# A change to a kernel

A Trainium2 kernel in raw Bass. Each change is traced through the code before it is run; then its result is given, and at the end why.

## The inputs

From the reference program:

~~~python
kernel_name = 'mk_perceiver_d2_seqx_r4_b8f390'
~~~

The reference program's inputs, by name, type and shape:

~~~text
x: float32 [16, 64, 256]
ctx_1024: float32 [16, 1601, 256]
mask_BxS_ik1: int32 [16, 64]
L0_xattn_Wq: float32 [256, 256]
L0_xattn_bq: float32 [256]
L0_xattn_Wk: float32 [256, 256]
L0_xattn_bk: float32 [256]
L0_xattn_Wv: float32 [256, 256]
L0_xattn_bv: float32 [256]
L0_xattn_Wfc: float32 [256, 256]
L0_xattn_bfc: float32 [256]
L0_attn_W_DQ: float32 [128, 16]
L0_attn_W_UQ: float32 [16, 128]
L0_attn_W_DKV: float32 [256, 16]
L0_attn_W_UKV: float32 [32, 256]
L0_attn_W_QR: float32 [64, 16]
L0_attn_W_KR: float32 [64, 16]
L0_attn_W_O: float32 [16, 16]
L0_attn_q_norm_w: float32 [16]
L0_attn_k_norm_w: float32 [16]
L0_ffn_tile_sigs: float32 [8, 32]
L0_ffn_W: float32 [8, 256, 256]
L0_ffn_b: float32 [8, 256]
L1_xattn_Wq: float32 [256, 256]
L1_xattn_bq: float32 [256]
L1_xattn_Wk: float32 [256, 256]
L1_xattn_bk: float32 [256]
L1_xattn_Wv: float32 [256, 256]
L1_xattn_bv: float32 [256]
L1_attn_W_in: float32 [2056, 256]
L1_attn_conv_w: float32 [512, 1, 4]
L1_attn_conv_b: float32 [512]
L1_attn_A_log: float32 [8, 64]
L1_attn_D: float32 [8]
L1_attn_dt_bias: float32 [8]
L1_attn_W_out: float32 [256, 512]
L1_ffn_gate_w: float32 [64, 256]
L1_ffn_gate_bias: float32 [64]
L1_ffn_We_gate: float32 [64, 256, 128]
L1_ffn_We_up: float32 [64, 256, 128]
L1_ffn_We_down: float32 [64, 128, 256]
L1_ffn_Ws_gate: float32 [256, 128]
L1_ffn_Ws_up: float32 [256, 128]
L1_ffn_Ws_down: float32 [128, 256]
~~~

## The kernel

This version passes the check below. Parts that the changes do not touch are left out, as marked.

~~~python
import math
from contextlib import ExitStack
import numpy as np
import concourse.bass as bass
from concourse import mybir
F32 = mybir.dt.float32
I32 = mybir.dt.int32
BF16 = mybir.dt.bfloat16
ALU = mybir.AluOpType
ACT = mybir.ActivationFunctionType
AX = mybir.AxisListType.X
ds = bass.ds
P = 128
B, S, D = 16, 64, 256
T = B * S
NT = T // P
DH = D // P
NK = 1601
KC = NK // P
# ... lines 20 to 27 left out
E, FE = 64, 128
# ... lines 29 to 32 left out
def bc(ap, axis, n):
    shape = list(ap.shape)
    shape.insert(axis, n)
    return ap.unsqueeze(axis).broadcast_to(shape)
def wait(eng, sem, value):
    if isinstance(value, int) and value <= 0:
        return
    eng.wait_ge(sem, value)
def perceiver(nc, a, out):
    with ExitStack() as ctx:
        def sb(name, shape, dt=F32, own=ctx, side="left"):
            return own.enter_context(nc.sbuf_tensor(name, shape, dt, side=side))
        def sem(name, own=ctx):
            return own.enter_context(nc.semaphore(name))
        ps = ctx.enter_context(nc.psum_tensor("ps", [P, 8, 512], F32))
        xt = sb("xt", [P, NT, D])
        xn = sb("xn", [P, NT, D])
        xnT = sb("xnT", [P, DH, T])
        ident = sb("ident", [P, P])
# ... lines 52 to 58 left out
        y_rows = nc.dram_tensor("y_rows", (P * P + T * 8, D), F32).ap()
        s_x = sem("x_loaded")
# ... lines 61 to 65 left out
        s_tr = sem("ln_tile_transposed")
        s_cp = sem("ln_xnT_copied")
        ln_done, ln_groups = [0], [0]
        def plan_norm(*ends):
            r, g0 = ln_done[0], ln_groups[0]
            ln_done[0] += 1
            ln_groups[0] += len(ends)
            return r, g0, tuple(zip((0,) + ends[:-1], ends))
        def norm_stats(p):
            nc.vector.bn_stats(stats[:, ds(p, 1), :].rearrange("p o x -> p (o x)"), xt[:, ds(p, 1), :].rearrange("p o d -> p (o d)"))
        def norm_moments(dve, plan, g, counted=0):
            a_, b_ = plan[2][g]
            for j in range(max(a_, counted), b_):
                nc.vector.bn_stats(stats[:, j, :], xt[:, j, :])
            dve.drain()
            for j in range(a_, b_):
                nc.vector.bn_aggr(mv[:, j, :], stats[:, j, :])
            dve.drain()
            nc.vector.tensor_scalar_add(vare[:, a_:b_], mv[:, a_:b_, 1], 1e-5).then_inc(s_stat, 1)
        def norm_roots(pool, plan, g):
            a_, b_ = plan[2][g]
            pool.wait_ge(s_stat, plan[1] + g + 1)
            nc.gpsimd.tensor_tensor(rstd[:, a_:b_], vare[:, a_:b_], neghalf[:, 0:b_ - a_], ALU.pow).then_inc(s_rstd, 1)
        def norm_apply(dve, plan, g):
            dve.wait_ge(s_rstd, plan[1] + g + 1)
# ... lines 91 to 110 stand in the diff
            def put(self, name, shape, src, dt=F32):
                t = sb("w_" + name, shape, dt, own=self.own, side=self.side)
                self.loads.append((t[:], src, self.s))
                return t
            def plain(self, name, src, dt=F32):
                return self.put(name, list(a[src].shape), a[src], dt)
            def rows(self, name, src):
                n = a[src].shape[0] // P
                return self.put(name, [P, n, a[src].shape[1]], a[src].rearrange("(h p) e -> p h e", h=n))
            def on_all(self, name, src):
                return self.put(name, [P, a[src].shape[0]], a[src].partition_broadcast(P))
# ... lines 122 to 148 stand in the diff
                          a["ctx_T"][ds(q * 4, 4), :, :].rearrange("x p k -> p x k")).then_inc(s[u], 16)
        def load_rows(eng, q, u, ctxN, s):
            eng.dma_start(ctxN[:, u, :, 0:KC, :].rearrange("p b c d -> p b (c d)"),
                          a["ctx_1024"][ds(q * 2, 2), 0:KC * P, :].rearrange("b (p c) d -> p b (c d)", c=KC)
                          ).then_inc(s[u], 16)
            eng.dma_start(ctxN[0:KR, u, :, KC, :],
                          a["ctx_1024"][ds(q * 2, 2), KC * P:NK, :].rearrange("b p d -> p b d")).then_inc(s[u], 16)
# ... lines 156 to 167 stand in the diff
        s_ex = sem("x_exp_done")
        s_pt = sem("x_probs_transposed")
        s_pca = sem("x_probsT_copied_act")
        s_pcv = sem("x_probsT_copied_dve")
        s_pv = sem("x_pv_done")
# ... lines 173 to 187 stand in the diff
            r = x_done[0]
            p0 = r * NT
# ... lines 190 to 254 stand in the diff
            ssum = own("ssum", [P, 2])
            rsum = own("rsum", [P, 2])
            groups = [(0, 4), (4, 8), (8, 12), (12, 13)]
            with nc.Block(no_gpsimd_drain=True) as block:
                def pe_scores(pe, p, u, q):
                    wait(pe, s_qc, (p + p0) + 1)
                    pe.wait_ge(s_ctxT[u], q * 16 + rt + 16)
                    wait(pe, s_ex, (p + p0))
# ... lines 263 to 268 left out
                    mm.then_inc(s_sc, 1)
                def pe_transposes(pe, p, u):
                    pe.wait_ge(s_ex, (p + p0) + 1)
                    for g, (c0, c1) in enumerate(groups):
                        if g < 2:
                            wait(pe, s_pca if g == 0 else s_pcv, 2 * (p + p0))
                        else:
                            pe.wait_ge(s_pca if g == 2 else s_pcv, 2 * (p + p0) + 1)
                        for c in range(c0, c1):
                            k = P if c < KC else KR
                            src = prob[:, u, c:KC * P:KC] if c < KC else prob[:, u, KC * P:NK]
                            mm = pe.transpose(ps[0:k, 4 + g % 2, (c - c0) * P:(c - c0 + 1) * P], src, ident[:])
                        mm.then_inc(s_pt, 1)
                def pe_pv(pe, p, u, q):
                    pe.wait_ge(s_pca, 2 * (p + p0) + 2)
                    pe.wait_ge(s_pcv, 2 * (p + p0) + 2)
                    pe.wait_ge(s_ctx[u], q * 32 + rr + 32)
                    wait(pe, s_un, (p + p0))
                    if not (isinstance(p, int) and p < 2):
                        pe.wait_ge(s_res, p + p0 - 1)
# ... lines 289 to 291 left out
                            mm = pe.matmul(ps[64 * b:64 * b + 64, 6, 0:D], pT[0:k, u, c, 64 * b:64 * b + 64],
                                           ctxN[0:k, u, b, c, :], start=c == 0, stop=c == NC_ - 1)
                    mm.then_inc(s_pv, 1)
# ... lines 295 to 350 stand in the diff
                    step(2, 0, 1, 0)
                    with pe.Fori(1, NT // 2 - 1) as i:
# ... lines 353 to 359 stand in the diff
                    norm_turn(pe, following, 0, 2)
# ... lines 361 to 367 stand in the diff
                    if prep:
                        prep.values(pe)
                    norm_turn(pe, following, 4, 6)
                    if prep:
                        prep.scores(pe)
                    norm_turn(pe, following, 6, NT)
                def vec_max(dve, p, u):
                    dve.wait_ge(s_sc, (p + p0) + 1)
# ... lines 376 to 379 left out
                    nc.vector.tensor_tensor(nb[:, u:u + 1], rowc[:, ds(p, 1)], en[:, u:u + 1], ALU.subtract).then_inc(s_mx, 1)
                def copy_group(eng, op, p, u, g, s):
                    c0, c1 = groups[g]
                    eng.wait_ge(s_pt, 4 * (p + p0) + g + 1)
                    if not (isinstance(p, int) and p < 2):
                        wait(eng, s_pv, (p + p0) - 1)
# ... lines 386 to 388 left out
                def vec_norm(dve, p, u):
                    dve.wait_ge(s_pv, (p + p0) + 1)
                    if not (isinstance(p, int) and p < 2):
                        wait(dve, s_ut, (p + p0) - 1)
# ... lines 393 to 395 left out
                def vec_residual(dve, p):
                    dve.wait_ge(s_omm, p + p0 + 1)
# ... lines 398 to 403 stand in the diff
                        nc.vector.memset(neghalf[:], -0.5)
# ... lines 405 to 437 stand in the diff
                        step(i * 2 + 2, 0)
                    if prep:
                        prep.constants(dve)
# ... lines 441 to 452 left out
                def act_exp(act, p, u):
                    act.wait_ge(s_mx, (p + p0) + 1)
                    if not (isinstance(p, int) and p < 2):
                        wait(act, s_pt, 4 * (p + p0) - 4)
                        wait(act, s_un, (p + p0) - 1)
                    nc.scalar.activation(prob[:, u, :], ps[:, 0:4, :].rearrange("p a n -> p (a n)")[:, 0:NK], ACT.Exp,
                                         bias=nb[:, u:u + 1], scale=1.0 / 16, accum_out=ssum[:, u:u + 1]).then_inc(s_ex, 1)
# ... lines 460 to 500 stand in the diff
                    norm_copies(act, following, 6, NT)
                @block.gpsimd
# ... lines 503 to 521 stand in the diff
                    norm_roots(pool, following, 1)
                @block.sync
                def _(sp):
                    def step(p, u, last=False):
                        if not last:
                            sp.wait_ge(s_sc, (p + p0) + 1)
                            load_columns(sp, p + 2, u, ctxT, s_ctxT)
                        if not (isinstance(p, int) and p < 1):
                            sp.wait_ge(s_pv, (p + p0))
# ... lines 531 to 540 left out
        def weights_latent(st):
            W = Weights(st, sem("latent_weights_loaded"))
# ... lines 543 to 553 left out
        def latent_preparation(w, st, sem):
# ... lines 555 to 663 left out
        def latent_and_ffn(w, prep, x1, sem):
# ... lines 665 to 675 left out
            def latent_attention():
                st = ExitStack()
                own = lambda name, shape, dt=F32: sb("la_" + name, shape, dt, own=st)
                HT = T // 2
# ... lines 680 to 850 left out
                with nc.Block(no_gpsimd_drain=True) as block:
# ... lines 852 to 861 left out
                    def _(pe):
                        def scores(j):
# ... lines 864 to 873 left out
                            mm.then_inc(s_sc, 1)
# ... lines 875 to 902 left out
                    def _(dve):
                        def soft(j):
                            u = j % 2
                            dve.wait_ge(s_sc, j + 1)
# ... lines 907 to 912 left out
                        def norm(j):
# ... lines 914 to 919 left out
                            nc.vector.tensor_tensor(av[:, u, :, :], o[:, :, 0:HD0], bc(rden[:, u, :], 2, HD0), ALU.mult).then_inc(s_nm, 1)
# ... lines 921 to 936 left out
                    def _(act):
                        for j in range(NT):
# ... lines 939 to 944 left out
                            for g in range(2):
                                act.wait_ge(s_pt, 2 * j + g + 1)
                                nc.scalar.copy(pT[:, u, 4 * g:4 * g + 4, :],
# ... lines 948 to 954 stand in the diff
                yo = sb("ffn_rows", [P, 4, 2, D], F32, own=st)
                yt = xn
                s_wd = sem("ffn_weights_placed_dve")
                s_wa = sem("ffn_weights_placed_act")
                s_wp = sem("ffn_weights_placed_pool")
                s_mm = sem("ffn_product")
                s_bias = sem("ffn_bias_added")
                s_yo = [sem("ffn_rows_copied_act"), sem("ffn_rows_copied_dve")]
# ... lines 963 to 968 left out
                with nc.Block(no_gpsimd_drain=True) as block:
                    def digits_of(eng, u):
                        return eng.value_load(choice[0:1, u // 2:u // 2 + 1], min_val=0, max_val=8 ** 8 - 1)
                    def place(eng, op, u, digits, which, s):
                        wait(eng, s_mm, u - RING + 1)
                        for g in which:
                            t = (digits >> (3 * (4 * (u % 2) + g))) & 7
                            op(wp[:, u % RING, g, :, :], wf[:, ds(t * DH, DH), :]).then_inc(s, 1)
# ... lines 977 to 991 left out
                    def _(pool):
                        pool.wait_ge(s_fw, n_fw)
                        for u in range(0, 16, 2):
# ... lines 995 to 997 left out
                            nc.gpsimd.tensor_tensor(xt[:, u // 2, :], xt[:, u // 2, :], fbias[:], ALU.add).then_inc(s_bias, 1)
                    @block.tensor
                    def _(pe):
                        pe.matmul(ps[:, 7, 0:D], sel[:].rearrange("t b s -> t (b s)"), fb[:], start=True, stop=True).then_inc(s_fb, 1)
                        for u in range(16):
                            pe.wait_ge(s_wd, 2 * u + 2)
                            pe.wait_ge(s_wa, sum(len(by_act(x)) for x in range(u + 1)))
                            pe.wait_ge(s_wp, sum(len(by_pool(x)) for x in range(u + 1)))
                            for h in range(DH):
                                for g in range(4):
                                    s0 = (4 * u + g) % (S // 2)
# ... lines 1009 to 1014 stand in the diff
                            act.wait_ge(s_yo[0], 2 * q + 2)
                            act.wait_ge(s_yo[1], 2 * q + 2)
# ... lines 1017 to 1021 left out
                        for u in range(16):
# ... lines 1023 to 1025 left out
                            if u in (4, 8):
                                take(act, nc.scalar.copy, u // 2 - 2, s_yo[0])
                            if u == 10:
                                move(0)
# ... lines 1030 to 1035 stand in the diff
                        dve.wait_ge(s_fb, 1)
                        nc.vector.tensor_copy(fbias[:], ps[:, 7, 0:D]).then_inc(s_fbc, 1)
                        for u in range(16):
                            if u % 2 == 0:
                                digits = digits_of(dve, u)
                            place(dve, nc.vector.tensor_copy, u, digits, (0, 2), s_wd)
                            if u in (6, 10):
# ... lines 1043 to 1058 stand in the diff
                     cw=W.plain("cw", "L1_attn_conv"), cb=W.plain("cb", "L1_attn_conv_b"), al=W.plain("al", "L1_attn_A_log"),
                     dcol=W.put("dcol", [P, CI], a["L1_attn_D2"][0].partition_broadcast(P)),
                     dcol2=W.put("dcol2", [P, CI], a["L1_attn_D2"][1].partition_broadcast(P)),
                     dtb=W.on_all("dtb", "L1_attn_dt_bias"), c_sel=W.plain("c_sel", "c_segments"), c_lvl=W.plain("c_lvl", "c_levels"))
            w["loaded"], w["loads"] = W.s, 16 * len(W.loads)
            return w, W.loads
        def state_space(w, w_moe, sync_first):
            st = ExitStack()
# ... lines 1067 to 1069 left out
            s_w, n_w = w["loaded"], w["loads"]
# ... lines 1071 to 1082 left out
            PC = 4 * S
# ... lines 1084 to 1109 left out
            s_sc = sem("ss_segments_copied")
# ... lines 1111 to 1525 left out
        def experts(w):
# ... lines 1527 to 1564 left out
            tiles = own("tiles", [P, E])
# ... lines 1566 to 1875 left out
            with nc.Block(no_gpsimd_drain=True) as block:
# ... lines 1877 to 2026 left out
                def _(sp):
# ... lines 2028 to 2037 left out
                    first = whole_fours(sp)
                    second = halves_fours(sp)
# ... lines 2040 to 2056 left out
            with nc.Block(no_gpsimd_drain=True) as block:
                @block.sync
                def _(sp):
# ... lines 2060 to 2062 left out
                    for j in range(NT):
                        src = y_rows[P * P + j * 8 * P:P * P + (j + 1) * 8 * P, :].rearrange("(p k) d -> p (k d)", k=8)
                        if j < NT - 1:
                            sp.dma_start(yg[:, j, :], src).then_inc(s_yg[j], 16)
                        else:
                            sp.dma_start(yg[:, j, 0:4 * D], src[:, 0:4 * D]).then_inc(s_yg[j], 16)
                            sp.dma_start(yg[:, j, 4 * D:8 * D], src[:, 4 * D:8 * D]).then_inc(s_yl2, 16)
# ... lines 2070 to 2081 left out
                def _(act):
                    for j in range(1, NT, 2):
                        for k in range(8):
                            ins = nc.scalar.activation(diag[:, j // 2, k, :], ident[:], ACT.Copy, scale=w8[:, j, k:k + 1])
                        ins.then_inc(s_dg, 1)
                    for j in range(NT):
                        act.wait_ge(s_ya, j + 1)
                        act.dma_start(out.rearrange("(j b) s d -> j (b s) d", b=2)[j], xt[:, j, :]).then_inc(s_out, 16)
                    act.wait_ge(s_out, 16 * NT)
                @block.vector
                def _(dve):
                    for j in range(NT):
                        if j % 2 == 0:
                            dve.wait_ge(s_yg[j], 16)
                            y = yg[:, j, :].rearrange("p (k d) -> p k d", k=8)
                            for k in range(8):
                                ins = nc.vector.scalar_tensor_tensor(xt[:, j, :], y[:, k, :], w8[:, j, k:k + 1], xt[:, j, :], ALU.mult, ALU.add)
                                dve.drain()
                        else:
                            dve.wait_ge(s_ws, j // 2 + 1)
                            ins = nc.vector.tensor_tensor(xt[:, j, :], xt[:, j, :], ps[:, j // 2, 0:D], ALU.add)
                        ins.then_inc(s_ya, 1)
            st.close()
        lat = ExitStack()
        w_la, loads_la = weights_latent(lat)
        used, signals = [], ExitStack()
        def passing(name):
            used.append(signals.enter_context(nc.semaphore(name)))
            return used[-1]
# ... lines 2111 to 2121 stand in the diff
            load_columns(sp, 1, 1, bufs0[1], s_ctxT)
            load_rows(sp, 1, 1, bufs0[0], s_ctx)
        cross_attention("x0", w_x0, True, bufs0, x0_first, lambda sp: issue(sp, loads_la), prep)
        x0.close()
        x1 = ExitStack()
        def x1_memory():
            bufs1 = context_buffers("x1", x1)
            w_x1, loads_x1 = weights_x1(x1)
            def first(sp):
                issue(sp, loads_x1)
                load_columns(sp, 0, 0, bufs1[1], s_ctxT)
                load_rows(sp, 0, 0, bufs1[0], s_ctx)
            def second(sp):
# ... lines 2135 to 2141 stand in the diff
        def x1_second(sp):
# ... lines 2143 to 2149 stand in the diff
        w_moe, loads_moe = weights_moe(moe)
        state_space(w_mix, w_moe, lambda sp: issue(sp, loads_moe))
        mix.close()
        experts(w_moe)
        moe.close()
def _constants():
# ... lines 2156 to 2168 left out
    for l in range(LV):
        w = 32 >> l
        mid = tc // (2 * w) * 2 * w + w - 1
        right = tc > mid
# ... lines 2173 to 2243 left out
~~~

## The check

Each version is built for the chip and then run in the instruction-level simulator with its race detector on. The run must end, and the outputs must be finite and agree with the reference within bounds. A version can fail by a data race, a semaphore race, a deadlock, NaN or inf, wrong values, a read of memory that it has not written, or a refusal by the build. The simulator fills memory that was never written with NaN and refuses most reads of bytes that still belong to an earlier tile.

## Change 1, to the kernel above

~~~diff
--- before.py
+++ after.py
@@ -91,20 +91,22 @@
             for j in range(*plan[2][g]):
                 nc.vector.tensor_scalar(xn[:, j, :], xt[:, j, :], mv[:, j, 0:1], rstd[:, j:j + 1],
                                         ALU.subtract, ALU.mult).then_inc(s_xn, 1)
-        def norm_turn(pe, plan, j0, j1):
+        def norm_turn(pe, plan, j0, j1, place=None):
             r = plan[0]
             for j in range(j0, j1):
                 pe.wait_ge(s_xn, r * NT + j + 1)
-                wait(pe, s_cp, r * NT + j - 3 if j > 3 else 0)
+                wait(pe, s_cp, r * NT + j - 3 if j > 3 and not place else 0)
+                bank, col = place(j) if place else (j % 4, 0)
                 for h in range(DH):
-                    mm = pe.transpose(ps[:, j % 4, h * P:(h + 1) * P], xn[:, j, h * P:(h + 1) * P], ident[:])
+                    mm = pe.transpose(ps[:, bank, col + h * P:col + (h + 1) * P], xn[:, j, h * P:(h + 1) * P], ident[:])
                 mm.then_inc(s_tr, 1)
-        def norm_copies(act, plan, j0, j1):
+        def norm_copies(act, plan, j0, j1, place=None):
             r = plan[0]
             for j in range(j0, j1):
-                act.wait_ge(s_tr, r * NT + j + 1)
+                act.wait_ge(s_tr, r * NT + (j | 1 if place else j) + 1)
+                bank, col = place(j) if place else (j % 4, 0)
                 nc.scalar.copy(xnT[:, :, j * P:(j + 1) * P],
-                               ps[:, j % 4, 0:D].rearrange("p (h t) -> p h t", h=DH)).then_inc(s_cp, 1)
+                               ps[:, bank, col:col + D].rearrange("p (h t) -> p h t", h=DH)).then_inc(s_cp, 1)
         class Weights:
             def __init__(self, own, s, side="left"):
                 self.own, self.s, self.loads, self.side = own, s, [], side
@@ -122,27 +124,75 @@
         def issue(eng, loads):
             for dst, src, s in loads:
                 eng.dma_start(dst, src).then_inc(s, 16)
+        def joined_weights(l, w, r, banks, st, side):
+            wq, wk, bq, bk = (w[k] for k in ("wq", "wk", "bq", "bk"))
+            b_turn, b_joined, b_small = banks
+            class joined:
+                turned = sb(l + "turned", [P, DH, D], own=st, side=side)
+                small = sb(l + "joined_biases", [P, D + 3], own=st, side=side)
+                def pe_turn(pe, src, bank):
+                    for h in range(DH):
+                        for g in range(DH):
+                            mm = pe.transpose(ps[:, bank, g * D + h * P:g * D + (h + 1) * P], src[:, h, g * P:(g + 1) * P], ident[:])
+                    mm.then_inc(s_wt, 1)
+                def pe_join(pe, right, bank):
+                    for h in range(DH):
+                        for g in range(DH):
+                            mm = pe.matmul(ps[:, bank, h * D:(h + 1) * D], joined.turned[:, g, h * P:(h + 1) * P], right[:, g, :],
+                                           start=g == 0, stop=g == DH - 1)
+                    mm.then_inc(s_wp, 1)
+                def pe_queries(pe):
+                    pe.wait_ge(w["loaded"], w["loads"])
+                    joined.pe_turn(pe, wq, b_turn)
+                    for e in range(DH):
+                        for g in range(DH):
+                            pe.matmul(ps[:, b_small, D + 1 + e:D + 2 + e], wk[:, g, e * P:(e + 1) * P], bq[:, g:g + 1],
+                                      start=g == 0, stop=g == DH - 1)
+                    pe.wait_ge(s_wf, 2 * r + 1)
+                    joined.pe_join(pe, wk, b_joined)
+                def pe_constants(pe):
+                    for g in range(DH):
+                        pe.matmul(ps[:, b_small, 0:D], bk[:, g:g + 1].broadcast_to([P, P]), joined.turned[:, g, :],
+                                  start=g == 0, stop=g == DH - 1)
+                    for g in range(DH):
+                        mm = pe.matmul(ps[:, b_small, D:D + 1], bq[:, g:g + 1].broadcast_to([P, P]), bk[:, g:g + 1],
+                                       start=g == 0, stop=g == DH - 1)
+                    mm.then_inc(s_wp, 1)
+                def act_queries(act):
+                    act.wait_ge(s_wt, 2 * r + 1)
+                    nc.scalar.copy(joined.turned[:].rearrange("p h d -> p (h d)"), ps[:, b_turn, :]).then_inc(s_wf, 1)
+                    act.wait_ge(s_wp, 4 * r + 1)
+                    nc.scalar.copy(joined.small[:, D + 1:D + 3], ps[:, b_small, D + 1:D + 3])
+                    nc.scalar.copy(wq[:].rearrange("p h d -> p (h d)"), ps[:, b_joined, :]).then_inc(s_wc, 1)
+                def act_constants(act):
+                    act.wait_ge(s_wp, 4 * r + 2)
+                    nc.scalar.copy(joined.small[:, 0:D + 1], ps[:, b_small, 0:D + 1]).then_inc(s_wc, 1)
+            return joined
         def weights_x0(st):
             W = Weights(st, sem("x0_query_weights_loaded"))
             W2 = Weights(st, sem("x0_weights_loaded"))
-            w = dict(wq=W.rows("x0_wqT", "L0_xattn_WqT"), bq=W.plain("x0_bq", "L0_xattn_bq"),
-                     wk=W.rows("x0_wk", "L0_xattn_Wk"), bk=W.plain("x0_bk", "L0_xattn_bk"),
-                     maski=W.put("maski", [P, T], a["mask_BxS_ik1"].rearrange("b s -> (b s)").partition_broadcast(P), I32),
-                     maskci=W.plain("maskci", "mask_col", I32),
+            W1 = Weights(st, sem("x0_masks_loaded"))
+            w = dict(wq=W.rows("x0_wqT", "L0_xattn_WqT"), wk=W.rows("x0_wk", "L0_xattn_Wk"),
+                     bq=W.plain("x0_bq", "L0_xattn_bq"), bk=W.plain("x0_bk", "L0_xattn_bk"),
+                     maskci=W1.plain("maskci", "mask_col", I32),
+                     maski=W1.put("maski", [P, T], a["mask_BxS_ik1"].rearrange("b s -> (b s)").partition_broadcast(P), I32),
                      wv=W2.rows("x0_wvT", "L0_xattn_WvT"), wfc=W2.rows("x0_wfcT", "L0_xattn_WfcT"),
                      bv=W2.plain("x0_bv", "L0_xattn_bv"), bout=W2.on_all("x0_bfc", "L0_xattn_bfc"))
             w["maskf"] = w["maski"][:].bitcast(F32)
             w["maskcf"] = w["maskci"][:].bitcast(F32)
             w["negc"] = sb("negc", [P, NT], own=st)
             w["loaded"], w["loads"] = W.s, 16 * len(W.loads)
+            w["loaded1"], w["loads1"] = W1.s, 16 * len(W1.loads)
             w["loaded2"], w["loads2"] = W2.s, 16 * len(W2.loads)
-            return w, W.loads, W2.loads
+            w["joined"] = joined_weights("x0", w, 0, (4, 5, 6), st, "left")
+            return w, W.loads, W1.loads, W2.loads
         def weights_x1(st):
             W = Weights(st, sem("x1_weights_loaded"), "right")
             w = dict(wq=W.rows("x1_wq", "L1_xattn_Wq"), wk=W.rows("x1_wkT", "L1_xattn_WkT"), wv=W.rows("x1_wv", "L1_xattn_Wv"),
                      bq=W.plain("x1_bq", "L1_xattn_bq"), bk=W.plain("x1_bk", "L1_xattn_bk"), bv=None,
                      bout=W.on_all("x1_bv", "L1_xattn_bv"))
             w["loaded"], w["loads"] = w["loaded2"], w["loads2"] = W.s, 16 * len(W.loads)
+            w["joined"] = joined_weights("x1", w, 1, (0, 1, 2), st, "right")
             return w, W.loads
         def load_columns(eng, q, u, ctxT, s):
             eng.dma_start(ctxT[:, u, :, :, :].rearrange("p b h k -> p (b h) k"),
@@ -156,12 +206,13 @@
         s_ctx = [sem(f"ctx_rows_loaded{u}") for u in range(2)]
         s_ctxT = [sem(f"ctx_cols_loaded{u}") for u in range(2)]
         x_done = [0]
-        s_qmm = sem("x_q_product")
-        s_q = sem("x_q_ready")
+        s_wt = sem("x_weight_turned")
+        s_wf = sem("x_weight_copied")
+        s_wp = sem("x_weight_product")
+        s_wc = sem("x_joined_weight_ready")
+        s_bo = sem("x0_out_bias_ready")
         s_q2mm = sem("x_qk_product")
-        s_qb = sem("x_q_dot_bk")
         s_q2 = sem("x_qk_ready")
-        s_rc = sem("x_constants_ready")
         s_qc = sem("x_qcur_ready")
         s_sc = sem("x_scores_done")
         s_mx = sem("x_max_taken")
@@ -173,15 +224,13 @@
         s_un = sem("x_u_normalised")
         s_ut = sem("x_u_transposed")
         s_uc = sem("x_uT_copied")
-        s_vmm = sem("x_v_product")
-        s_v = sem("x_v_ready")
         s_omm = sem("x_out_product")
         s_res = sem("x_residual_added")
         s_bias = sem("x_out_bias_added")
         def context_buffers(l, own):
             return (sb(l + "ctxN", [P, 2, 2, NC_, D], own=own, side="right"),
                     sb(l + "ctxT", [P, 2, 2, DH, NK], own=own, side="right"))
-        def cross_attention(l, weights, masked, bufs, sync_first, sync_second, prep=None):
+        def cross_attention(l, weights, masked, bufs, sync_first, sync_second, prep=None, arrive=None):
             st = ExitStack()
             rt = x_done[0] * 16 * (NT // 2)
             rr = x_done[0] * 32 * (NT // 2)
@@ -190,65 +239,47 @@
             x_done[0] += 1
             ctxN, ctxT = bufs
             w = weights
-            plan, following = plan_norm(4, 8), plan_norm(6, 8)
+            plan, following = plan_norm(2, NT), plan_norm(6, NT)
             lr = plan[0]
             own = lambda name, shape, dt=F32: sb(l + name, shape, dt, own=st)
             wq, wk, wv, bq, bk, bv = (w[k] for k in ("wq", "wk", "wv", "bq", "bk", "bv"))
             s_w = w["loaded"]
-            QT = xn[:].rearrange("p j d -> p (j d)").rearrange("p (h t) -> p h t", h=DH)
-            Q2T = xnT
+            joined = w["joined"]
+            turned, small = joined.turned, joined.small
+            Q2 = own("Q2", [P, NT, DH, P])
             rowc = own("rowc", [P, NT])
-            def pe_queries(pe, n, banks):
+            def late_place(j):
+                return 4 + j // 4 + j // 6, j % 2 * D
+            first, second, third = (0, 2), (2, 4), (4, 8)
+            def pe_queries(pe, tiles, place, apart=True):
+                t0, t1 = tiles
                 for e in range(DH):
+                    bank, col = place[e]
                     for h in range(DH):
-                        mm = pe.matmul(ps[:, banks[e], :], wq[:, h, e * P:(e + 1) * P], xnT[:, h, n * 512:(n + 1) * 512],
+                        mm = pe.matmul(ps[:, bank, col:col + (t1 - t0) * P], wq[:, h, e * P:(e + 1) * P], xnT[:, h, t0 * P:t1 * P],
                                        start=h == 0, stop=h == DH - 1)
-                    mm.then_inc(s_qmm, 1)
-            def pe_carried(pe, n, banks):
-                pe.wait_ge(s_q, 4 * r + 2 * n + 2)
+                    if apart or e == DH - 1:
+                        mm.then_inc(s_q2mm, 1)
+            def vec_queries(dve, tiles, place, counts):
+                t0, t1 = tiles
                 for e in range(DH):
-                    for h in range(DH):
-                        mm = pe.matmul(ps[:, banks[e], :], wk[:, h, e * P:(e + 1) * P], QT[:, h, n * 512:(n + 1) * 512],
-                                       start=h == 0, stop=h == DH - 1)
-                    mm.then_inc(s_q2mm, 1)
-            def pe_constants(pe, n, bank):
-                for j in range(4):
-                    for h in range(DH):
-                        mm = pe.matmul(ps[:, bank, j:j + 1], QT[:, h, (4 * n + j) * P:(4 * n + j + 1) * P], bk[:, h:h + 1],
-                                       start=h == 0, stop=h == DH - 1)
-                mm.then_inc(s_qb, 1)
-            def act_queries(act, n, banks):
-                for e in range(DH):
-                    act.wait_ge(s_qmm, 4 * r + 2 * n + e + 1)
-                    nc.scalar.activation(QT[:, e, n * 512:(n + 1) * 512], ps[:, banks[e], :], ACT.Identity,
-                                         bias=bq[:, e:e + 1]).then_inc(s_q, 1)
-            def vec_carried(dve, n, banks):
-                for e in range(DH):
-                    dve.wait_ge(s_q2mm, 4 * r + 2 * n + e + 1)
-                    dst = Q2T[:, e, n * 512:(n + 1) * 512]
+                    bank, col = place[e]
+                    dve.wait_ge(s_q2mm, 5 * r + counts[e])
+                    dst = Q2[:, t0:t1, e, :]
+                    src = ps[:, bank, col:col + (t1 - t0) * P].rearrange("p (j t) -> p j t", j=t1 - t0)
                     if masked:
-                        ins = nc.vector.tensor_tensor(dst, ps[:, banks[e], :], w["maskf"][:, n * 512:(n + 1) * 512], ALU.mult)
+                        ins = nc.vector.scalar_tensor_tensor(dst, src, small[:, D + 1 + e:D + 2 + e],
+                                                             w["maskf"][:, t0 * P:t1 * P].rearrange("p (j t) -> p j t", j=t1 - t0),
+                                                             ALU.add, ALU.mult)
                     else:
-                        ins = nc.vector.tensor_copy(dst, ps[:, banks[e], :])
+                        ins = nc.vector.tensor_scalar(dst, src, small[:, D + 1 + e:D + 2 + e], None, ALU.add)
                     ins.then_inc(s_q2, 1)
-            def vec_constants(dve, n, bank):
-                dve.wait_ge(s_qb, 2 * r + n + 1)
-                tiles = slice(4 * n, 4 * n + 4)
-                if masked:
-                    nc.vector.scalar_tensor_tensor(rowc[:, tiles], ps[:, bank, 0:4], 1.0 / 16, w["maskcf"][:, tiles],
-                                                   ALU.mult, ALU.mult).then_inc(s_rc, 1)
-                    dve.drain()
-                    nc.vector.tensor_tensor(rowc[:, tiles], rowc[:, tiles], w["negc"][:, tiles], ALU.add)
-                    dve.drain()
-                else:
-                    nc.vector.tensor_scalar(rowc[:, tiles], ps[:, bank, 0:4], 1.0 / 16, None, ALU.mult).then_inc(s_rc, 1)
-                    dve.drain()
+            place_first, place_second, place_third = ((4, 0), (5, 0)), ((5, 0), (5, D)), ((4, 0), (5, 0))
             qcur = own("qcur", [P, 2, DH, P])
             prob = own("prob", [P, 2, NK])
             pT = own("pT", [P, 2, NC_, P])
             un = own("un", [P, 2, D])
             UT = own("UT", [P, 2, DH, P])
-            vT = own("vT", [P, 2, DH, P])
             mx = own("mx", [P, 2])
             en = own("en", [P, 2])
             nb = own("nb", [P, 2])
@@ -295,56 +326,61 @@
                 def pe_ut(pe, p, u):
                     pe.wait_ge(s_un, (p + p0) + 1)
                     wait(pe, s_uc, (p + p0))
-                    if masked:
-                        wait(pe, s_v, p)
                     for h in range(DH):
                         mm = pe.transpose(ps[:, 7, h * P:(h + 1) * P], un[:, u, h * P:(h + 1) * P], ident[:])
                     mm.then_inc(s_ut, 1)
-                def pe_v(pe, p, u):
-                    if masked:
-                        if isinstance(p, int) and p == 0:
-                            pe.wait_ge(w["loaded2"], w["loads2"])
-                        pe.wait_ge(s_uc, p + 1)
-                        for e in range(DH):
-                            for h in range(DH):
-                                mm = pe.matmul(ps[:, 7, D + e * P:D + (e + 1) * P], wv[:, h, e * P:(e + 1) * P], UT[:, u, h, :],
-                                               start=h == 0, stop=h == DH - 1)
-                        mm.then_inc(s_vmm, 1)
                 def pe_out(pe, p, u):
-                    if masked:
-                        pe.wait_ge(s_v, p + 1)
-                    else:
-                        pe.wait_ge(s_uc, p + p0 + 1)
-                    src, ww = (vT, w["wfc"]) if masked else (UT, wv)
+                    pe.wait_ge(s_uc, p + p0 + 1)
                     for h in range(DH):
-                        mm = pe.matmul(ps[:, 6, D:2 * D], src[:, u, h, :], ww[:, h, :], start=h == 0, stop=h == DH - 1)
+                        mm = pe.matmul(ps[:, 6, D:2 * D], UT[:, u, h, :], wv[:, h, :], start=h == 0, stop=h == DH - 1)
                     mm.then_inc(s_omm, 1)
+                def pe_join_values(pe):
+                    pe.wait_ge(s_wf, 2)
+                    for g in range(DH):
+                        mm = pe.matmul(ps[:, 6, 0:D], bv[:, g:g + 1].broadcast_to([P, P]), w["wfc"][:, g, :], start=g == 0, stop=g == DH - 1)
+                    mm.then_inc(s_wp, 1)
+                    pe.wait_ge(s_uc, 1)
+                    joined.pe_join(pe, w["wfc"], 7)
+                    pe.wait_ge(s_bo, 1)
                 @block.tensor
                 def _(pe):
                     if r == 0:
                         pe.wait_ge(s_const, 16)
-                    norm_turn(pe, plan, 0, NT)
-                    pe.wait_ge(s_w, w["loads"])
-                    pe.wait_ge(s_cp, lr * NT + NT)
-                    pe_queries(pe, 0, (0, 1))
-                    pe_carried(pe, 0, (4, 5))
-                    pe_constants(pe, 0, 2)
-                    pe.wait_ge(s_rc, 2 * r + 1)
+                    if masked:
+                        joined.pe_queries(pe)
+                    norm_turn(pe, plan, 0, 2)
+                    pe.wait_ge(s_wc, 3 * r + 1)
+                    pe.wait_ge(s_cp, lr * NT + 2)
+                    pe_queries(pe, first, place_first)
+                    if masked:
+                        joined.pe_constants(pe)
                     pe_scores(pe, 0, 0, 0)
-                    pe_queries(pe, 1, (6, 7))
+                    norm_turn(pe, plan, 2, 4, late_place)
+                    pe.wait_ge(s_wc, 3 * r + 2)
+                    norm_turn(pe, plan, 4, NT, late_place)
+                    pe.wait_ge(s_cp, lr * NT + 4)
+                    pe_queries(pe, second, place_second, False)
+                    pe.wait_ge(s_q2, 6 * r + 4)
                     pe_transposes(pe, 0, 0)
-                    pe_carried(pe, 1, (6, 7))
-                    pe.wait_ge(s_q2, 4 * r + 4)
-                    pe_constants(pe, 1, 7)
                     def step(p, u, q, qb):
                         pe_scores(pe, p, u, q)
-                        if not (isinstance(p, int) and p < 2):
-                            pe_v(pe, p - 2, u)
+                        if isinstance(p, int) and p == 1:
+                            pe.wait_ge(s_pca, 2 * p0 + 2)
+                            pe.wait_ge(s_pcv, 2 * p0 + 2)
+                            pe.wait_ge(s_cp, lr * NT + NT)
+                            pe_queries(pe, third, place_third)
+                        if masked and isinstance(p, int) and p == 2:
+                            pe_join_values(pe)
                         pe_pv(pe, p - 1, 1 - u, qb)
+                        if isinstance(p, int) and p == 1:
+                            pe.wait_ge(s_q2, 6 * r + 6)
                         pe_transposes(pe, p, u)
-                        if isinstance(p, int) and p == 1:
-                            pe.wait_ge(s_rc, 2 * r + 2)
+                        if masked and isinstance(p, int) and p == 2:
+                            pe.wait_ge(s_wc, 3)
                         pe_ut(pe, p - 1, 1 - u)
+                        if masked and isinstance(p, int) and p == 1:
+                            pe.wait_ge(w["loaded2"], w["loads2"])
+                            joined.pe_turn(pe, wv, 6)
                         if not (isinstance(p, int) and p < 2):
                             pe_out(pe, p - 2, u)
                     step(1, 1, 0, 0)
@@ -353,7 +389,6 @@
                         step(i * 2 + 1, 1, i, i)
                         step(i * 2 + 2, 0, i + 1, i)
                     step(NT - 1, 1, NT // 2 - 1, NT // 2 - 1)
-                    pe_v(pe, NT - 2, 0)
                     pe_pv(pe, NT - 1, 1, NT // 2 - 1)
                     if prep:
                         prep.composites(pe)
@@ -361,7 +396,6 @@
                     pe_ut(pe, NT - 1, 1)
                     pe_out(pe, NT - 2, 0)
                     norm_turn(pe, following, 2, 3)
-                    pe_v(pe, NT - 1, 1)
                     norm_turn(pe, following, 3, 4)
                     pe.wait_ge(s_res, p0 + NT - 1)
                     pe_out(pe, NT - 1, 1)
@@ -398,6 +432,20 @@
                     nc.vector.tensor_tensor(xt[:, ds(p, 1), :], xt[:, ds(p, 1), :], ps[:, 6:7, D:2 * D], ALU.add).then_inc(s_res, 1)
                     dve.drain()
                     norm_stats(p)
+                def vec_constants(dve, t0, t1):
+                    scratch = prob[:, 1, 0:(t1 - t0) * D].rearrange("p (j d) -> p j d", d=D)
+                    dve.wait_ge(s_wc, 3 * r + 2)
+                    nc.vector.tensor_tensor(scratch, xn[:, t0:t1, :], bc(small[:, 0:D], 1, t1 - t0), ALU.mult)
+                    dve.drain()
+                    nc.vector.tensor_reduce(rowc[:, t0:t1], scratch, AX, ALU.add)
+                    dve.drain()
+                    nc.vector.tensor_scalar(rowc[:, t0:t1], rowc[:, t0:t1], small[:, D:D + 1], 1.0 / 16, ALU.add, ALU.mult)
+                    dve.drain()
+                    if masked:
+                        nc.vector.tensor_tensor(rowc[:, t0:t1], rowc[:, t0:t1], w["maskcf"][:, t0:t1], ALU.mult)
+                        dve.drain()
+                        nc.vector.tensor_tensor(rowc[:, t0:t1], rowc[:, t0:t1], w["negc"][:, t0:t1], ALU.add)
+                        dve.drain()
                 @block.vector
                 def _(dve):
                     if r == 0:
@@ -405,33 +453,47 @@
                         dve.drain()
                     if r == 0:
                         dve.wait_ge(s_x, 16)
+                    def come(j0, j1):
+                        if arrive:
+                            arrive(dve, j0, j1)
+                    come(0, 2)
                     norm_moments(dve, plan, 0)
-                    norm_moments(dve, plan, 1)
+                    come(2, 5)
                     norm_apply(dve, plan, 0)
-                    norm_apply(dve, plan, 1)
-                    dve.wait_ge(s_w, w["loads"])
+                    come(5, NT)
                     if masked:
+                        dve.wait_ge(w["loaded1"], w["loads1"])
                         nc.vector.tensor_copy(w["maskf"], w["maski"][:])
                         nc.vector.tensor_copy(w["maskcf"], w["maskci"][:])
                         dve.drain()
                         nc.vector.tensor_scalar(w["negc"][:], w["maskcf"], -NEG, NEG, ALU.mult, ALU.add)
-                        dve.drain()
-                    vec_carried(dve, 0, (4, 5))
-                    vec_constants(dve, 0, 2)
+                    for j in range(2, 5):
+                        norm_stats(j)
+                    dve.wait_ge(s_wc, 3 * r + 1)
+                    vec_queries(dve, first, place_first, (1, 2))
+                    norm_moments(dve, plan, 1, 5)
+                    vec_constants(dve, *first)
+                    norm_apply(dve, plan, 1)
                     vec_max(dve, 0, 0)
+                    vec_queries(dve, second, place_second, (3, 3))
                     copy_group(dve, nc.vector.tensor_copy, 0, 0, 1, s_pcv)
                     copy_group(dve, nc.vector.tensor_copy, 0, 0, 3, s_pcv)
-                    vec_carried(dve, 1, (6, 7))
-                    vec_constants(dve, 1, 7)
+                    vec_constants(dve, 2, NT)
                     def step(p, u):
+                        if masked and isinstance(p, int) and p == 2:
+                            dve.wait_ge(s_wp, 3)
+                            nc.vector.tensor_tensor(w["bout"][:], w["bout"][:], ps[:, 6, 0:D], ALU.add).then_inc(s_bo, 1)
                         vec_max(dve, p, u)
+                        if isinstance(p, int) and p == 1:
+                            vec_queries(dve, third, place_third, (4, 5))
                         vec_norm(dve, p - 1, 1 - u)
                         copy_group(dve, nc.vector.tensor_copy, p, u, 1, s_pcv)
                         copy_group(dve, nc.vector.tensor_copy, p, u, 3, s_pcv)
+                        if isinstance(p, int) and p == 2:
+                            dve.wait_ge(s_bias, NT * r + NT)
                         if not (isinstance(p, int) and p < 2):
                             vec_residual(dve, p - 2)
                     step(1, 1)
-                    dve.wait_ge(s_bias, NT * r + NT)
                     step(2, 0)
                     with dve.Fori(1, NT // 2 - 1) as i:
                         step(i * 2 + 1, 1)
@@ -460,41 +522,36 @@
                 def act_ut(act, p, u):
                     act.wait_ge(s_ut, p + p0 + 1)
                     nc.scalar.copy(UT[:, u, :, :], ps[:, 7, 0:D].rearrange("p (h t) -> p h t", h=DH)).then_inc(s_uc, 1)
-                def act_v(act, p, u):
-                    if masked:
-                        if isinstance(p, int) and p == 0:
-                            act.wait_ge(w["loaded2"], w["loads2"])
-                        act.wait_ge(s_vmm, p + 1)
-                        for e in range(DH):
-                            ins = nc.scalar.activation(vT[:, u, e, :], ps[:, 7, D + e * P:D + (e + 1) * P], ACT.Identity,
-                                                       bias=bv[:, e:e + 1])
-                        ins.then_inc(s_v, 1)
                 @block.scalar
                 def _(act):
-                    norm_copies(act, plan, 0, NT)
-                    act.wait_ge(s_w, w["loads"])
-                    act_queries(act, 0, (0, 1))
+                    if masked:
+                        joined.act_queries(act)
+                    norm_copies(act, plan, 0, 2)
+                    if masked:
+                        joined.act_constants(act)
+                    norm_copies(act, plan, 2, 4, late_place)
                     act_exp(act, 0, 0)
-                    act_queries(act, 1, (6, 7))
                     copy_group(act, nc.scalar.copy, 0, 0, 0, s_pca)
                     copy_group(act, nc.scalar.copy, 0, 0, 2, s_pca)
+                    norm_copies(act, plan, 4, NT, late_place)
                     def step(p, u):
                         act_exp(act, p, u)
-                        if not (isinstance(p, int) and p < 2):
-                            act_v(act, p - 2, u)
+                        if masked and isinstance(p, int) and p == 2:
+                            act.wait_ge(s_wp, 4)
+                            nc.scalar.copy(wv[:].rearrange("p h d -> p (h d)"), ps[:, 7, :]).then_inc(s_wc, 1)
                         copy_group(act, nc.scalar.copy, p, u, 0, s_pca)
                         copy_group(act, nc.scalar.copy, p, u, 2, s_pca)
                         act_ut(act, p - 1, 1 - u)
                     step(1, 1)
+                    if masked:
+                        act.wait_ge(s_wt, 2)
+                        nc.scalar.copy(turned[:].rearrange("p h d -> p (h d)"), ps[:, 6, :]).then_inc(s_wf, 1)
                     step(2, 0)
                     with act.Fori(1, NT // 2 - 1) as i:
                         step(i * 2 + 1, 1)
                         step(i * 2 + 2, 0)
                     step(NT - 1, 1)
-                    act_v(act, NT - 2, 0)
                     act_ut(act, NT - 1, 1)
-                    act_v(act, NT - 1, 1)
-                    act.wait_ge(s_qc, p0 + NT)
                     norm_copies(act, following, 0, 6)
                     if prep:
                         prep.keep_scores(act)
@@ -503,19 +560,24 @@
                 def _(pool):
                     def load_q(p, u):
                         if not (isinstance(p, int) and p < 2):
-                            wait(pool, s_sc, (p + p0) - 1)
-                        nc.gpsimd.tensor_copy(qcur[:, u, :, :], Q2T[:, :, ds(p * P, P)]).then_inc(s_qc, 1)
+                            pool.wait_ge(s_sc, (p + p0) - 1)
+                        nc.gpsimd.tensor_copy(qcur[:, u, :, :], Q2[:, ds(p, 1), :, :].rearrange("p o h t -> p (o h) t")).then_inc(s_qc, 1)
                     norm_roots(pool, plan, 0)
-                    norm_roots(pool, plan, 1)
-                    pool.wait_ge(s_q2, 4 * r + 2)
+                    pool.wait_ge(s_q2, 6 * r + 2)
                     load_q(0, 0)
                     load_q(1, 1)
+                    norm_roots(pool, plan, 1)
+                    pool.wait_ge(s_q2, 6 * r + 4)
+                    load_q(2, 0)
+                    load_q(3, 1)
                     pool.wait_ge(w["loaded2"], w["loads2"])
+                    if masked:
+                        pool.wait_ge(s_bo, 1)
                     pool.wait_ge(s_xn, lr * NT + NT)
                     for j in range(NT):
                         nc.gpsimd.tensor_tensor(xt[:, j, :], xt[:, j, :], w["bout"][:], ALU.add).then_inc(s_bias, 1)
-                    pool.wait_ge(s_q2, 4 * r + 4)
-                    with pool.Fori(1, NT // 2) as i:
+                    pool.wait_ge(s_q2, 6 * r + 6)
+                    with pool.Fori(2, NT // 2) as i:
                         load_q(i * 2, 0)
                         load_q(i * 2 + 1, 1)
                     norm_roots(pool, following, 0)
@@ -948,7 +1010,7 @@
                                                ps[:, 4 + g, :].rearrange("p (i t) -> p i t", i=4)).then_inc(s_pc, 1)
                         norm_copies(act, following, 0, NT)
                 st.close()
-            def routed_ffn(first, second):
+            def routed_ffn(first, second, joined):
                 st = ExitStack()
                 RING = 3
                 wp = sb("ffn_position_weights", [P, RING, 4, DH, D], F32, own=st)
@@ -1009,6 +1071,10 @@
                                     mm = pe.matmul(ps[32 * g:32 * g + 32, u // 2, (u % 2) * D:(u % 2 + 1) * D], xnT[:, h, s0:T:S // 2],
                                                    wp[:, u % RING, g, h, :], start=h == 0, stop=h == DH - 1)
                             mm.then_inc(s_mm, 1)
+                        pe.wait_ge(s_yo[0], 2)
+                        pe.wait_ge(s_yo[1], 1)
+                        joined.pe_queries(pe)
+                        joined.pe_constants(pe)
                     @block.scalar
                     def _(act):
                         def move(q):
@@ -1030,6 +1096,8 @@
                         take(act, nc.scalar.copy, 4, s_yo[0])
                         take(act, nc.scalar.copy, 6, s_yo[0])
                         move(1)
+                        joined.act_queries(act)
+                        joined.act_constants(act)
                     @block.vector
                     def _(dve):
                         dve.wait_ge(s_fw, n_fw)
@@ -1043,16 +1111,20 @@
                                 take(dve, nc.vector.tensor_copy, u // 2 - 2, s_yo[1])
                         take(dve, nc.vector.tensor_copy, 5, s_yo[1])
                         take(dve, nc.vector.tensor_copy, 7, s_yo[1])
+                st.close()
+                def arrive(dve, j0, j1):
+                    if j0 == 0:
                         dve.wait_ge(s_yt, 4 * 16)
-                        for j in range(NT):
-                            dve.wait_ge(s_bias, j + 1)
-                            nc.vector.tensor_tensor(xt[:, j, :], xt[:, j, :], yt[:, j, :], ALU.add)
-                st.close()
+                        dve.wait_ge(s_bias, NT)
+                    for j in range(j0, j1):
+                        nc.vector.tensor_tensor(xt[:, j, :], xt[:, j, :], yt[:, j, :], ALU.add)
+                    dve.drain()
+                return arrive
             latent_attention()
             ctx_x1, w_x1, first, second = x1()
-            routed_ffn(first, second)
+            arrive = routed_ffn(first, second, w_x1["joined"])
             st.close()
-            return ctx_x1, w_x1
+            return ctx_x1, w_x1, arrive
         def weights_mixer(st):
             W = Weights(st, sem("mixer_weights_loaded"))
             w = dict(win=W.rows("win", "L1_attn_W_inT"), wdt=W.rows("wdt", "L1_attn_W_dtT"), wout=W.rows("wout", "L1_attn_W_outT"),
@@ -2111,11 +2183,12 @@
         prep = latent_preparation(w_la, lat, passing)
         x0 = ExitStack()
         bufs0 = context_buffers("x0", x0)
-        w_x0, loads_x0, loads_x0_out = weights_x0(x0)
+        w_x0, loads_x0, loads_x0_masks, loads_x0_out = weights_x0(x0)
         def x0_first(sp):
-            sp.dma_start(xt[:], a["x"].rearrange("(j b) s d -> (b s) j d", b=2)).then_inc(s_x, 16)
             sp.dma_start(ident[:], a["c_ident"]).then_inc(s_const, 16)
             issue(sp, loads_x0)
+            sp.dma_start(xt[:], a["x"].rearrange("(j b) s d -> (b s) j d", b=2)).then_inc(s_x, 16)
+            issue(sp, loads_x0_masks)
             load_columns(sp, 0, 0, bufs0[1], s_ctxT)
             load_rows(sp, 0, 0, bufs0[0], s_ctx)
             issue(sp, loads_x0_out)
@@ -2135,7 +2208,7 @@
                 load_columns(sp, 1, 1, bufs1[1], s_ctxT)
                 load_rows(sp, 1, 1, bufs1[0], s_ctx)
             return bufs1, w_x1, first, second
-        bufs1, w_x1 = latent_and_ffn(w_la, prep, x1_memory, passing)
+        bufs1, w_x1, arrive = latent_and_ffn(w_la, prep, x1_memory, passing)
         lat.close()
         mix = ExitStack()
         w_mix, loads_mix = weights_mixer(mix)
@@ -2143,7 +2216,7 @@
             issue(sp, loads_mix)
             for s in used:
                 sp.sem_clear(s)
-        cross_attention("x1", w_x1, False, bufs1, lambda sp: None, x1_second)
+        cross_attention("x1", w_x1, False, bufs1, lambda sp: None, x1_second, arrive=arrive)
         x1.close()
         signals.close()
         moe = ExitStack()
~~~

### Trace

1. The hunks in order, without judgement.
 - `norm_turn`/`norm_copies` gain `place`; the `s_cp` guard is dropped when `place` is given, and the copy waits for `s_tr` at `j | 1`.
 - New class `joined`: tiles `turned` and `small`, bank triples (4,5,6) for x0 and (0,1,2) for x1, and semaphores `s_wt`, `s_wf`, `s_wp`, `s_wc`. The x0 weights are split into three load groups.
 - Semaphores are swapped, and `plan_norm(2, NT)` replaces (4, 8). `Q2` replaces the query halves. `late_place` and `place_first/second/third` choose banks.
 - PE body: `pe_v` leaves, `pe_join_values` enters, the prologue is reordered.
 - DVE: `vec_constants`, `arrive`, `vec_queries` with counts. ACT: reordered prologue, `wv` overwritten. Pool: `s_q2` thresholds 2, 4, 6 and `s_bo`.
 - FFN: `joined.pe_queries` and `pe_constants` are appended on PE, with their ACT halves; the final add moves to `arrive`.
 - DMA order in `x0_first`, and `arrive` is passed to x1.

2. Do the semaphore totals agree across the two rounds? For r=0: `s_wt` reaches 1 by `pe_turn(wq)` and 2 by `pe_turn(wv)`. `s_wf` is 1, then 2. `s_wp` goes 1 (join), 2 (constants), 3 (bias), 4 (`pe_join` of wfc). `s_wc` goes 1, 2, 3. For r=1 the waits are `s_wt` 3, `s_wf` 3, `s_wp` 5 and 6, `s_wc` 4 and 5, matching `2 * r + 1`, `4 * r + 1`, `3 * r + 1`. `s_q2mm` gains 2+1+2 = 5 and `s_q2` gains 6 per round, as the waits assume. The counts hold.

3. Does the x0 prologue stall? PE turns wq, waits `s_wf` 1, joins. ACT supplies both `s_wf` and `s_wc` 1 before it reaches `norm_copies(act, plan, 0, 2)`. DVE reaches `norm_apply(dve, plan, 0)` with no PE dependence; Pool's `norm_roots(pool, plan, 0)` is first there. `pe_queries(first)` needs `s_wc` 1 and `s_cp` 2. DVE then raises `s_q2` to 2, Pool loads q 0 and 1, and `pe_scores(0)` proceeds. `norm_apply(dve, plan, 1)` needs Pool's roots after `load_q(1, 1)`, which need `s_stat` 2 from the moments issued before. No cycle appears here.

4. Are banks 4 and 5 free for the first late transposes? Bank 4 held the turned weight (read before `s_wf` 1), then `place_first` e=0. DVE's read of that is before `s_q2` 2, which precedes `s_qc` 1, on which `pe_scores(0)` waits. So `norm_turn(pe, plan, 2, 4, late_place)` may write bank 4. ACT waits for the pair through `j | 1`, so no copy of tile 2 runs while tile 3 is being written into the same bank. Ordered.

5. Where do tiles 4 to 7 go? `return 4 + j // 4 + j // 6, j % 2 * D`. By hand: j=2 → (4, 0); j=3 → (4, 256); j=4 → 4+1+0 = 5, col 0; j=5 → (5, 256); j=6 → 4+1+1 = 6, col 0; j=7 → (6, 256). Bank 6 held the small product; PE has `pe.wait_ge(s_wc, 3 * r + 2)` before these, so ACT has read it. Bank 5 is free of `place_first` readers, as in step 4.

6. When is bank 5 emptied? The reader is `norm_copies(act, plan, 4, NT, late_place)`. On ACT it stands after `act_exp(act, 0, 0)`, `copy_group(... 0, 0, 0, s_pca)` and `copy_group(... 0, 0, 2, s_pca)`. The last of those waits `s_pt` >= 4*0+2+1 = 3, so tile 4 is copied only after three groups of probability transposes have run.

7. What does PE do with bank 5 meanwhile? After `norm_turn(pe, plan, 4, NT, late_place)` it waits `s_cp` at `lr * NT + 4`, which covers tiles 0 to 3 only. Then `pe_queries(pe, second, place_second, False)` with `place_second` = ((5, 0), (5, D)) writes bank 5, columns 0:256 and 256:512. Those are exactly the columns of tiles 4 and 5. Next `pe_transposes(pe, 0, 0)` writes `ps[0:k, 4 + g % 2, ...]`, so groups 1 and 3 land in bank 5 as well. Is there any wait on `s_cp` 6 among these? Group 1 waits on `s_pcv` 0, group 3 on `s_pcv` >= 1; neither counts `s_cp`. Tiles 4 and 5 are therefore destroyed before ACT reads them, on every schedule.

8. Is ACT's late read also unordered with an access? Group 3 is (12, 13), writing `ps[0:KR, 5, 0:128]` right after group 2's `s_pt` increment, once DVE's group 1 copy is done. ACT's copy of tile 4 reads `ps[:, 5, 0:256]` after its own group 2 copy, released by the same increment. PE's group 3 write and ACT's tile 4 read overlap in bytes, and no wait of either names the other. DVE's `copy_group(... 0, 0, 3, s_pcv)` reads bank 5 too, unordered with ACT. The Trainium skill's PSUM page states that two engines on one bank and quadrant collide, reads against reads included. This is a race in x0, besides stale contents.

9. Does the third query block recover the data? It reads `xnT` columns 512:1024 after `s_cp` reaches NT. Tiles 4 and 5 there hold probability or query numbers, finite but false. The values would be wrong as well.

10. The FFN tail: `joined.pe_queries(pe)` is followed at once by `joined.pe_constants(pe)`. Banks 0, 1, 2 were emptied, as `s_yo[0]` >= 2 covers banks 0 and 2, and `s_yo[1]` >= 1 covers bank 1. After the join raises `s_wp` to 5, ACT reads `ps[:, b_small, D + 1:D + 3]` in bank 2, while PE starts writing `ps[:, b_small, 0:D]` in bank 2. In x0, `s_wc` 1 stands between the two halves; here no wait does. The columns are disjoint but the bank and quadrants are the same, so this is a second conflict of the same kind, met later.

11. Other new accesses: `bout` is added to by DVE before `s_bo`, and Pool waits for it. `wv` is overwritten by ACT after `s_wp` 4, and PE waits `s_wc` 3 before `pe_out(0)`. `vec_constants` uses `prob[:, 1]` before `vec_max` of pair 1, which releases the exp. SBUF grows by roughly 9 KiB net in x0; the lines do not allow a full total.

12. Weighing: steps 7 and 8 are met first, in the prologue of x0, and need no unlucky timing for the missing order to exist. The unordered bank 5 accesses should be reported by the race detector before outputs are compared; wrong values would follow otherwise. Step 10 adds a later conflict. The forecast is a data race on PSUM.

Verdict before the run: it fails with a data race (chance of passing: 4 in 100).

### Result

The version failed with a data race.

~~~text
PsumBankConflict: PSUM bank conflict (core 0): Activation READ(ps) and the earlier PE WRITE(ps) both use PSUM bank 5, partitions 0-31, and nothing orders them: the earlier instruction is PE instruction #69 and engine Activation is only synchronized with PE instructions through #68.
Prior Instruction I-141 :  PE Matmult wait:S[x_probsT_copied_dve]>=1 out=[dt.float32@ps_set+2560:[[4096, 65], [1, 128]]] in=[dt.float32@ident_set:[[128, 128], [1, 128]], dt.float32@x0prob_set+1536:[[3202, 128], [1, 65]]] start_tensor_calc=True stop_tensor_calc=True is_transpose=True tile_size=(128, 128) tile_position=(0, 0)  update:S[x_probs_transposed]++1
Current Instruction I-1006 : ACT TensorCopy wait:S[ln_tile_transposed]>=6 out=[dt.float32@xnT_set+512:[[2048, 128], [1024, 2], [1, 128]]] in=[dt.float32@ps_set+2560:[[4096, 128], [1, 256]]]  update:S[ln_xnT_copied]++1
~~~

## Trying a fix

Steps 5 to 8 found this: ACT I-1006, waiting `ln_tile_transposed` >= 6, copies tile 4 from bank 5 (`ps_set+2560`), while PE I-141, #69, writes group 3 there. Banks 6 and 7 must hold tiles 4 to 7. The FFN slip of step 10 needs its missing `s_wc` wait.

~~~diff
--- before.py
+++ after.py
@@ -152,4 +152,5 @@
                     joined.pe_join(pe, wk, b_joined)
                 def pe_constants(pe):
+                    pe.wait_ge(s_wc, 3 * r + 1)
                     for g in range(DH):
                         pe.matmul(ps[:, b_small, 0:D], bk[:, g:g + 1].broadcast_to([P, P]), joined.turned[:, g, :],
@@ -250,5 +251,5 @@
             rowc = own("rowc", [P, NT])
             def late_place(j):
-                return 4 + j // 4 + j // 6, j % 2 * D
+                return 4 + j // 4 * 2 + j // 6, j % 2 * D
             first, second, third = (0, 2), (2, 4), (4, 8)
             def pe_queries(pe, tiles, place, apart=True):
~~~

Tiles 4 and 5 move to bank 6, already emptied before `s_wc` `3 * r + 2`, and tiles 6 and 7 to bank 7. PE next writes either bank after `s_cp` reaches `lr * NT + NT`. The wait in `pe_constants` is redundant in x0; in the FFN, ACT reaches `s_wc` 4 without needing the constants, so no cycle forms. The left-out call of `sync_second`, which clears semaphores that `arrive` may still await, is the main remaining risk. Chance of passing: 87 in 100.

The patched version passed the check.

The run confirms that the two edits together pass; it tested neither alone, and the patched version was not run on a chip. The patch cures the fault and keeps the late tiles' overlap. "Banks 6 and 7 must hold tiles 4 to 7" is too strong: ACT could instead copy these tiles before `act_exp(act, 0, 0)`, with PE waiting for all, at the cost of overlap. The forecast's `sync_second` risk guesses at left-out lines.

## Why change 1 failed

The rule that decides the case is the message's own: two engines on one PSUM bank and the same 32-partition quadrant need an order between them, and the Trainium skill's PSUM page agrees. Before the change all eight transposes used banks 0 to 3, and PE waited `s_cp` at `lr * NT + NT` before any query product.

The fault would also give wrong results on a chip (not run): matmuls complete in program order, and the overwrite precedes ACT's read on every schedule, so `xnT` gets false data.

The trace in hindsight. The forecast was right. Steps 6 to 8 decided it. Step 9 is false in "probability or query numbers": group 1 is `(4, 8)`, four full chunks, so it rewrites all 512 columns on 128 partitions, and group 3 adds 128 columns on 65; only probability numbers remain. The growth in step 11 recomputes to 9,228 bytes per partition, which agrees with it.

Step 10's second conflict was not run: the simulator stopped earlier. The code supports it, since no wait on `s_wc` stood between the two halves in the FFN tail. The patched version does not have it: `pe.wait_ge(s_wc, 3 * r + 1)` now opens `pe_constants`. Step 10's claim about `s_yo` rested on the body of `take`, which is left out.

To carry over. When transposes or products are moved to new PSUM banks and their evacuation is placed later on another engine's queue, list every later write to each bank and check that the writer is ordered after that evacuation, by its own count, by that of a later compute instruction on its engine or by anything else that proves it complete, and not only after an earlier tile's. A read by another engine of the same bank and quadrant needs an order against the evacuation too.
